# A change to a kernel

A Trainium2 kernel in raw Bass. Each change is traced through the code before it is run; then its result is given, and at the end why.

## The inputs

From the reference program:

~~~python
kernel_name = 'mk_seq_postln_d1_jaxref_r8_70a0e4'
~~~

The reference program's inputs, by name, type and shape:

~~~text
L0_attn_states: float32 [8, 256, 128]
L0_attn_Wq: float32 [128, 1024]
L0_attn_bq: float32 [1024]
L0_attn_Wk: float32 [128, 1024]
L0_attn_bk: float32 [1024]
L0_attn_Wv: float32 [128, 1024]
L0_attn_bv: float32 [1024]
L0_attn_Wo: float32 [1024, 128]
L0_attn_bo: float32 [128]
L0_ffn_centroids: float32 [8, 128]
L0_ffn_ln_g: float32 [8, 128]
L0_ffn_ln_b: float32 [8, 128]
L0_ffn_w1: float32 [8, 512, 128]
L0_ffn_b1: float32 [8, 512]
L0_ffn_w2: float32 [8, 128, 512]
L0_ffn_b2: float32 [8, 128]
~~~

## The kernel

This version passes the check below. Parts that the changes do not touch are left out, as marked.

~~~python
import math
from contextlib import ExitStack
import concourse.bass as bass
from concourse import mybir
from concourse.alu_op_type import AluOpType as ALU
ACT = mybir.ActivationFunctionType
AX = mybir.AxisListType
F32 = mybir.dt.float32
F32R = mybir.dt.float32r
BF16 = mybir.dt.bfloat16
F16 = mybir.dt.float16
I32 = mybir.dt.int32
U32 = mybir.dt.uint32
P = 128
EPS = 1e-5
BLOCK_TILES = 4
# ... lines 17 to 23 stand in the diff
VALUE_FACTOR = 4096.0
def value_units(k):
    if k < 0:
        return (0, 1)
    if k < 5:
        return ((2, 3), (4,), (5,), (6,), (7, 8))[k]
    return (k + 4,)
def bank_plan(groups):
    last = groups // 8 - 1
    plan = [("q", 0), ("k", 0)] + [("v", m) for m in value_units(-1)]
    for k in range(groups):
        if k + 1 < groups:
            plan += [("q", k + 1), ("k", k + 1)]
# ... lines 37 to 54 stand in the diff
def attention_moe(nc, x, Wq, bq, Wk, bk, Wv, bv, Wo, bo, cen, ln_g, ln_b, w1, b1, w2, b2, out):
    B, S, D = x.shape
    HD = Wq.shape[1]
    E, F, _ = w1.shape
    N = B * S
    DH = 64
    C = HD // P
    BLOCKS = N // BLOCK
    FK = F // P
# ... lines 64 to 67 left out
    assert (S, D, DH * 2, C, BLOCK) == (2 * P, P, P, 8, 2 * S)
    slots = nc.dram_tensor("slots", [SLOTS, ROW], F32, kind="Internal").ap()
    x_rows = x.rearrange("b s d -> (b s) d")
    out_rows = out.rearrange("b s d -> (b s) d")
    with ExitStack() as ctx:
        def sb(name, shape, dt=F32):
            return ctx.enter_context(nc.sbuf_tensor(name, shape, dt))
        def sem(name):
            return ctx.enter_context(nc.semaphore(name))
        ps_scores = ctx.enter_context(nc.psum_tensor("ps_scores", [P, 3, 512], F32))
        ps_ctx = ctx.enter_context(nc.psum_tensor("ps_ctx", [P, 2, 512], F32))
        ps_work = ctx.enter_context(nc.psum_tensor("ps_work", [P, WORK_BANKS, 512], F32))
        ps_proj = ctx.enter_context(nc.psum_tensor("ps_proj", [P, 512], F32))
        EX = BLOCK_TILES * DV
        beside = ps_ctx[:, :, EX:EX + P]
        beside_aff = ps_ctx[:, 0, EX + P:EX + P + BLOCK_TILES * E]
        beside_rank = ps_ctx[:, 1, EX + P:EX + P + BLOCK_TILES * E]
        ps_down = [ps_scores[:, 2, 0:D], ps_proj[:, 0:D]]
        ident = sb("ident", [P, P])
        before = sb("before", [P, P], BF16)
# ... lines 88 to 98 left out
        b2_all = sb("b2_all", [P, E, D])
        x_all = sb("x_all", [P, N // P, D])
        xT_hi = sb("xT_hi", [P, 2, BLOCK], F32R)
        xT_lo = sb("xT_lo", [P, 2, BLOCK], F32R)
# ... lines 103 to 105 left out
        qT, kT, v32 = (w2T[:, n * 2 * BLOCK:(n + 1) * 2 * BLOCK].rearrange("p (a c) -> p a c", a=2) for n in range(3))
        v_hi = sb("v_hi", [P, BLOCK_TILES, 2 * C, DV], F16)
        v_lo = sb("v_lo", [P, BLOCK_TILES, 2 * C, DH], F16)
        p_hi = sb("p_hi", [P, 2, 3 * BLOCK], F16)
        p_lo = sb("p_lo", [P, 2, 3 * BLOCK], F16)
        log_factor = sb("log_factor", [P, 1])
        probs = sb("probs", [P, 2, 3 * BLOCK])
        rden = sb("rden", [P, 2, BLOCK_TILES, 1])
        ctxn = sb("ctxn", [P, 2, BLOCK_TILES, 2, DH])
        cT_hi = sb("cT_hi", [P, 2, BLOCK], F32R)
        cT_lo = sb("cT_lo", [P, 2, BLOCK], F32R)
        aT = sb("aT", [P, BLOCK])
        bv_row = sb("bv_row", [1, HD])
# ... lines 119 to 129 stand in the diff
        top_at = sb("top_at", [P, BLOCK_TILES, 8], U32)
        top_f = sb("top_f", [P, BLOCK_TILES, 1])
        exp_neg = sb("exp_neg", [P, BLOCK_TILES, 1])
        exp_one = sb("exp_one", [P, BLOCK_TILES, 1])
        chosen = sb("chosen", [P, BLOCK_TILES, E], BF16)
# ... lines 135 to 140 left out
        token_f = sb("token_f", [P, BLOCK_TILES, 1])
        w1n = sb("w1n", [P, E * FK, D])
# ... lines 143 to 156 left out
        table = sb("table", [P, 2, -(-TILES // 4) * 4], I32)
# ... lines 158 to 164 left out
        xx = over_weights(0, RING, D)
        fin = over_weights(0, RING, D)
        xg = over_weights(1, LOADS, ROW)
        nrm = over_weights(1, 2, D)
        hin = over_weights(1, 2, P)
        hT = over_weights(1, 2, FK * P)
        fy = over_weights(1, 2, D)
        fz = over_weights(1, 2, D)
# ... lines 173 to 200 left out
        work_filled = [sem(f"work_filled{b}") for b in range(WORK_BANKS)]
        work_drained = [sem(f"work_drained{b}") for b in range(WORK_BANKS)]
# ... lines 203 to 205 left out
        probs_masked = sem("probs_masked")
        p_hi_ready = sem("p_hi_ready")
        probs_ready = sem("probs_ready")
        v_split = sem("v_split")
        ctx_ready = sem("ctx_ready")
# ... lines 211 to 217 stand in the diff
        var_ready = sem("var_ready")
# ... lines 219 to 225 stand in the diff
        seen_ready = sem("seen_ready")
        slot_ready = sem("slot_ready")
        scatter_begun = sem("scatter_begun")
        scattered = sem("scattered")
# ... lines 230 to 237 left out
        nrm_ready = sem("nrm_ready")
# ... lines 239 to 247 left out
        GROUPS = 8 * BLOCKS
        plan = bank_plan(GROUPS)
        slots_of = slot_plan(BLOCKS)
        slots_before = [sum(len(v) for at, v in slots_of.items() if at < k) for k in range(GROUPS + 1)]
        place_in_plan = {what: at for at, what in enumerate(plan)}
        def work(kind, n):
            at = place_in_plan[(kind, n)]
            return at % WORK_BANKS, at // WORK_BANKS + 1
        def wait(eng, s, value):
            if value > 0:
                eng.wait_ge(s, value)
# ... lines 259 to 269 left out
        def _(sp):
# ... lines 271 to 291 left out
            for n in range(4):
                sp.dma_start(view[:, n * per:(n + 1) * per, :],
                             fill[:].unsqueeze(1).broadcast_to([P, per, ROW])).then_inc(slots_filled, 16)
# ... lines 295 to 301 left out
            def load_rows(j):
                if j >= LOADS:
                    sp.wait_ge(stored[j % LOADS], 16 * (j // LOADS))
                sp.dma_start(xg[:, j % LOADS, :], slots[bass.ds(rows[j], P), :]).then_inc(slots_loaded[j % LOADS], 16)
# ... lines 306 to 308 left out
            sp.wait_ge(scattered, 16 * BLOCKS * BLOCK_TILES)
# ... lines 310 to 316 left out
        def _(pool):
            count = [0]
            def link(ins):
                count[0] += 1
                ins.then_inc(pool_step, 1)
                pool.wait_ge(pool_step, count[0])
# ... lines 323 to 328 left out
            link(pool.iota(fill[:].bitcast(I32)[:, TOKEN:TOKEN + 1], pattern=[[0, 1]], base=N, channel_multiplier=1))
# ... lines 330 to 337 left out
            pool.iota(token_f[:], pattern=[[P, BLOCK_TILES]], base=0, channel_multiplier=1, allow_small_or_imprecise_dtypes=True)
            link(pool.memset(upto[:], 1.0))
            link(pool.affine_select(out=upto[:], in_=upto[:], compare_op=ALU.is_ge, fill=0.0, base=0,
                                    pattern=[[1, E], [-1, E]], channel_multiplier=0))
            link(pool.memset(v_hi[:, :, :, DH:DV], VALUE_FACTOR))
# ... lines 343 to 348 stand in the diff
            def mask(g, par):
                for part, (start, end, step) in enumerate(((0, 2 * BLOCK, S), (2 * BLOCK, 3 * BLOCK, P))):
                    pool.wait_ge(exp_done, 2 * g + part + 1)
# ... lines 352 to 381 stand in the diff
                pool.wait_ge(fin_ready, j + 1)
                pool.indirect_dma_start(out_rows, bass.IndirectOffsetOnAxis(
                    ap=xg.bitcast(U32)[:, j % LOADS, TOKEN:TOKEN + 1], axis=0), fin[:, j % RING, :], None,
                    bounds_check=N - 1, oob_is_err=False).then_inc(stored[j % LOADS], 16)
# ... lines 386 to 388 left out
        def _(act):
            def tanh_qk(g):
                for kind, dst, base in (("q", qT, BQ), ("k", kT, BK)):
                    b, n = work(kind, g)
                    act.wait_ge(work_filled[b], n)
                    act.activation(dst[:, g % 2, :], ps_work[:, b, :], ACT.Tanh,
                                   bias=small[:, base + g % 8:base + g % 8 + 1]).then_inc(work_drained[b], 1)
            def tanh_v(m):
                b, n = work("v", m)
                act.wait_ge(work_filled[b], n)
                wait(act, v_split, m - 1)
                act.activation(v32[:, m % 2, :], ps_work[:, b, :], ACT.Tanh).then_inc(work_drained[b], 1)
            def exp_scores(g):
                act.wait_ge(scores_ready, g + 1)
                ps = ps_scores[:].rearrange("p b c -> p (b c)")
                for cols in (slice(0, 2 * BLOCK), slice(2 * BLOCK, 3 * BLOCK)):
                    act.activation(probs[:, g % 2, cols], ps[:, cols], ACT.Exp, scale=DH ** -0.5,
                                   bias=log_factor[:]).then_inc(exp_done, 1)
            def high_probs(g):
                for part, cols in enumerate((slice(0, 2 * BLOCK), slice(2 * BLOCK, 3 * BLOCK))):
                    act.wait_ge(probs_masked, 2 * g + part + 1)
                    act.copy(p_hi[:, g % 2, cols], probs[:, g % 2, cols]).then_inc(p_hi_ready, 1)
            def high_ctx(g):
                b, n = work("ctxT", g)
                act.wait_ge(work_filled[b], n)
                act.copy(cT_hi[:, g % 2, :], ps_work[:, b, :]).then_inc(cT_hi_ready, 1)
# ... lines 415 to 427 stand in the diff
                act.copy(w_hi[n][:, h * HALF:(h + 1) * HALF], stage[:, at:at + HALF]).then_inc(w_hi_ready[n][h], 1)
            act.wait_ge(memset_done, 1)
            act.dma_start(small_rows[BQ:BQ + C, :], bq.rearrange("(c p) -> c p", p=P)).then_inc(qk_bias_loaded, 16)
            act.dma_start(small_rows[BK:BK + C, :], bk.rearrange("(c p) -> c p", p=P)).then_inc(qk_bias_loaded, 16)
            for row, n, src in ((BO, 1, bo.rearrange("(c p) -> c p", p=P)), (B1, E * FK, b1.rearrange("e (k p) -> (e k) p", p=P)),
                                (LG, E, ln_g), (LB, E, ln_b), (CEN, E, cen)):
                act.dma_start(small_rows[row:row + n, :], src).then_inc(small_loaded, 16)
# ... lines 435 to 437 left out
            act.copy(small[:, 0:2 * C], ps_ctx[:, 0, 0:2 * C]).then_inc(small_ready, 1)
# ... lines 439 to 446 left out
            act.copy(small[:, 2 * C:SMALL], ps_ctx[:, 1, 2 * C:SMALL]).then_inc(small_ready, 1)
            act.wait_ge(small_ready, 2)
            for k in range(GROUPS):
# ... lines 450 to 454 left out
                    tanh_qk(k + 1)
                if k == 1:
                    act.wait_ge(wout_loaded, 16)
                    act.copy(w_hi[3][:], stage[:, 3 * HD:4 * HD]).then_inc(wout_hi_ready, 1)
# ... lines 459 to 466 stand in the diff
                if k == 0:
# ... lines 468 to 474 stand in the diff
                act.wait_ge(turned, n + 1)
                dst = wbv[:, n, 0:F] if n < E else w2T[:, (n - E) * F:(n - E + 1) * F]
                act.copy(dst, ps_scores[:, n % 3, :]).then_inc(turn_drained, 1)
# ... lines 478 to 489 stand in the diff
                    act.activation(hT[:, j % 2, k * P:(k + 1) * P], ps_scores[:, j % 2, k * P:(k + 1) * P], ACT.Relu,
                                   bias=wst[:, j % RING, F + k:F + k + 1]).then_inc(hT_ready, 1)
            def twice(j):
                act.wait_ge(slots_loaded[j % LOADS], 16 * (j // LOADS + 1))
                act.mul(xx[:, j % RING, :], xg[:, j % LOADS, 0:D], 2.0).then_inc(twice_ready, 1)
# ... lines 495 to 504 left out
        def _(dve):
            links = [0]
            def link(ins):
                links[0] += 1
                ins.then_inc(dve_step, 1)
                dve.wait_ge(dve_step, links[0])
            def low_weights(n, h):
                at = n * HD + h * HALF
                dve.wait_ge(w_hi_ready[n][h], 1)
                dve.tensor_tensor(w_lo[n][:, h * HALF:(h + 1) * HALF], stage[:, at:at + HALF],
                                  w_hi[n][:, h * HALF:(h + 1) * HALF],
                                  ALU.subtract).then_inc((wq_split, wk_split, wv_split)[n], 1)
            def split_bv(h):
                cols = slice(h * HALF, (h + 1) * HALF)
                link(dve.tensor_copy(bv_parts[0:1, cols], bv_row[:, cols]))
                dve.tensor_tensor(bv_parts[32:33, cols], bv_row[:, cols], bv_parts[0:1, cols],
                                  ALU.subtract).then_inc(bv_split, 1)
            def split_xT(blk, src, cols):
                link(dve.tensor_copy(xT_hi[:, blk % 2, cols], src))
                return dve.tensor_tensor(xT_lo[:, blk % 2, cols], src, xT_hi[:, blk % 2, cols], ALU.subtract)
            def split_first_xT():
                dve.wait_ge(small_turned, 1)
                split_xT(0, ps_proj[:], slice(0, BLOCK)).then_inc(xT_split, 2)
            def split_xT_beside(blk, h):
                src = beside
                hi, lo = (w[:, blk % 2, h * 2 * P:(h + 1) * 2 * P].rearrange("p (a c) -> p a c", a=2)
                          for w in (xT_hi, xT_lo))
                link(dve.tensor_copy(hi, src))
                dve.tensor_tensor(lo, src, hi, ALU.subtract).then_inc(beside_drained, 1)
                dve.sem_inc(xT_split, 1)
            def normalise(g):
                dve.wait_ge(ctx_ready, g + 1)
                c = ps_ctx[:, :, 0:BLOCK_TILES * DV].rearrange("p h (t e) -> p h t e", e=DV)
                link(dve.reciprocal(rden[:], c[:, :, :, DH:DV]))
                dve.tensor_tensor(ctxn[:, g % 2].rearrange("p t h d -> p h t d"), c[:, :, :, 0:DH],
                                  rden[:].broadcast_to([P, 2, BLOCK_TILES, DH]), ALU.mult).then_inc(ctx_normed, 1)
            def low_probs(g, part):
                cols = (slice(0, 2 * BLOCK), slice(2 * BLOCK, 3 * BLOCK))[part]
                dve.wait_ge(p_hi_ready, 2 * g + part + 1)
                dve.tensor_tensor(p_lo[:, g % 2, cols], probs[:, g % 2, cols], p_hi[:, g % 2, cols],
                                  ALU.subtract).then_inc(probs_ready, 1)
            def split_v(m):
                b, n = work("v", m)
                t, heads = m % 4, slice(m % 8 // 4 * C, (m % 8 // 4 + 1) * C)
                dve.wait_ge(work_drained[b], n)
                src, hi = v32[:, m % 2, :].rearrange("p (h d) -> p h d", d=DH), v_hi[:, t, heads, 0:DH]
                link(dve.tensor_scalar(hi, src, VALUE_FACTOR, None, ALU.mult))
                dve.scalar_tensor_tensor(out=v_lo[:, t, heads, :], in0=src, scalar=VALUE_FACTOR, in1=hi,
                                         op0=ALU.mult, op1=ALU.subtract).then_inc(v_split, 1)
            def low_ctx(g):
                b, n = work("ctxT", g)
                dve.wait_ge(cT_hi_ready, g + 1)
                dve.tensor_tensor(cT_lo[:, g % 2, :], ps_work[:, b, :], cT_hi[:, g % 2, :],
                                  ALU.subtract).then_inc(work_drained[b], 1)
            def stats_of(tiles):
                for t in tiles:
                    last = dve.bn_stats(stats[:, t, :], y[:, t, :])
                return last
            def moments():
# ... lines 564 to 570 stand in the diff
                dve.sem_inc(beside_drained, 1)
                link(stats_of((2 * h, 2 * h + 1)))
                if h == 1:
                    moments()
            def residual_1(blk):
                b, n = work("attn", blk)
                dve.wait_ge(work_filled[b], n)
                dve.tensor_tensor(y[:].rearrange("p t d -> p (t d)"), ps_work[:, b, :],
                                  x_all[:, blk * BLOCK_TILES:(blk + 1) * BLOCK_TILES, :].rearrange("p t d -> p (t d)"),
                                  ALU.add).then_inc(work_drained[b], 1)
                dve.wait_ge(work_drained[b], n)
# ... lines 582 to 627 stand in the diff
            def take_ranks_beside(blk):
                add_region(beside_rank)
                dve.sem_inc(beside_drained, 1)
            def take_ranks(blk):
                b, n = work("rank", blk)
                dve.wait_ge(work_filled[b], n)
# ... lines 634 to 644 stand in the diff
                dve.tensor_scalar(token_f[:], token_f[:], float(BLOCK), None, ALU.add)
                if blk < BLOCKS - 1:
                    link(dve.tensor_reduce(block_sum[:], chosen[:].rearrange("p t e -> p e t"), AX.X, ALU.add))
                    dve.tensor_tensor(seen[:].unsqueeze(2), seen[:].unsqueeze(2), block_sum[:], ALU.add).then_inc(seen_ready, 1)
            dve.wait_ge(small_ready, 1)
            split_first_xT()
            low_weights(0, 0)
            low_weights(1, 0)
# ... lines 653 to 661 left out
            dve.tensor_copy(cenT[:], small[:, CEN:CEN + E])
            dve.memset(seen[:], 0.0).then_inc(seen_ready, 1)
            def drain_beside(k):
                for kind, b, h in slots_of.get(k, ()):
                    if kind == "xT":
# ... lines 667 to 674 stand in the diff
                        take_ranks_beside(b)
            dve.wait_ge(x_loaded[1], 16)
            for k in range(GROUPS):
                i, s = k % 8, k // 8
# ... lines 679 to 690 left out
                    low_weights(1, 1)
                if k == 1:
                    dve.wait_ge(wout_hi_ready, 1)
                    dve.tensor_tensor(w_lo[3][:], stage[:, 3 * HD:4 * HD], w_hi[3][:], ALU.subtract).then_inc(wout_split, 1)
# ... lines 695 to 722 stand in the diff
            link(dve.tensor_copy(n_e[:], ps_work[:, b, 0:E]))
            link(dve.tensor_tensor(over[:], n_e[:].unsqueeze(2).broadcast_to([P, E, 16]),
                                   thresholds[:].unsqueeze(1).broadcast_to([P, E, 16]), ALU.is_gt))
            link(dve.tensor_reduce(tiles_e[:].unsqueeze(2), over[:], AX.X, ALU.add))
            link(dve.tensor_tensor(ends8[:], upto[:], tiles_e[:].unsqueeze(1).broadcast_to([P, E, E]), ALU.mult))
            link(dve.tensor_reduce(ends[:].unsqueeze(2), ends8[:], AX.X, ALU.add))
            link(dve.tensor_tensor(past[:], tile_ids[:].unsqueeze(2).broadcast_to([P, TILES, E]),
                                   ends[:].unsqueeze(1).broadcast_to([P, TILES, E]), ALU.is_ge))
            dve.tensor_reduce(exp_of[:].unsqueeze(2), past[:], AX.X, ALU.add)
            link(dve.tensor_tensor(past_t[:], past[:], tiles_e[:].unsqueeze(1).broadcast_to([P, TILES, E]), ALU.mult))
            link(dve.tensor_reduce(skipped[:].unsqueeze(2), past_t[:], AX.X, ALU.add))
            link(dve.tensor_tensor(row_of[:], tile_ids[:], skipped[:], ALU.subtract))
            link(dve.tensor_scalar(row_of2[:], row_of[:], float(P), None, ALU.mult))
            dve.tensor_scalar(table[:, 0, 0:TILES], exp_of[:], float(E - 1), None, ALU.min)
            link(dve.scalar_tensor_tensor(out=table[:, 1, 0:TILES], in0=exp_of[:], scalar=float(N), in1=row_of2[:],
                                          op0=ALU.mult, op1=ALU.add))
            dve.sem_inc(table_ready, 1)
# ... lines 740 to 747 stand in the diff
                dve.wait_ge(wst_loaded[j % RING], 16 * (j // RING + 1))
                dve.tensor_scalar(hin[:, p, :], ps_work[:, p, 0:P], w[:, F + FK:F + FK + 1],
                                  w[:, F + FK + 1:F + FK + 2], ALU.mult, ALU.add).then_inc(hin_ready, 1)
            dve.wait_ge(table_ready, 1)
            experts = table_row(0, mybir.EngineType.DVE, E - 1)
            def add_b2(j):
                e = experts[j]
                dve.wait_ge(f_filled, j + 1)
                dve.tensor_tensor(fy[:, j % 2, :], ps_down[j % 2],
                                  b2_all[:].rearrange("p e d -> p (e d)")[:, bass.ds(e * D, D)],
                                  ALU.add).then_inc(f_drained, 1)
            def residual(j):
                dve.wait_ge(f_drained, j + 1)
                dve.wait_ge(twice_ready, j + 1)
                dve.scalar_tensor_tensor(out=fz[:, j % 2, :], in0=fy[:, j % 2, :],
                                         scalar=xg[:, j % LOADS, ALPHA:ALPHA + 1], in1=xx[:, j % RING, :],
                                         op0=ALU.mult, op1=ALU.add).then_inc(fz_ready, 1)
            def stats_out(j):
                dve.wait_ge(fz_ready, j + 1)
                dve.bn_stats(st3[:, j % 2, :], fz[:, j % 2, :]).then_inc(st3_ready, 1)
            def moments_out(j):
                dve.wait_ge(st3_ready, j + 1)
                dve.bn_aggr(mv3[:, j % 2, :], st3[:, j % 2, :]).then_inc(mvout_ready, 1)
            def inverse_out(j):
                dve.wait_ge(sdout_ready, j + 1)
                dve.reciprocal(rs3[:, j % 2, :], sd3[:, j % 2, :]).then_inc(rs3_ready, 1)
            def norm_out(j):
# ... lines 775 to 778 left out
                dve.tensor_scalar(fin[:, j % RING, :], fz[:, p, :], mv3[:, p, 0:1], rs3[:, p, :], ALU.subtract,
                                  ALU.mult).then_inc(fin_ready, 1)
# ... lines 781 to 786 left out
        def _(pe):
            def fill_work(kind, n):
                b, n = work(kind, n)
                wait(pe, work_drained[b], n - 1)
                return b
            def drained(kind, n):
                b, n = work(kind, n)
                pe.wait_ge(work_drained[b], n)
            def transposes(b, tiles):
                for t in range(BLOCK_TILES):
                    last = pe.transpose(ps_work[:, b, t * P:(t + 1) * P], tiles[t], ident[:])
                last.then_inc(work_filled[b], 1)
# ... lines 799 to 806 left out
            def project_qk(g):
                blk, i = g // 8, g % 8
                if i == 0:
                    pe.wait_ge(xT_split, 2 * (blk + 1))
                for w, kind in enumerate(("q", "k")):
                    if g in (0, 4):
                        pe.wait_ge((wq_split, wk_split)[w], 1 + g // 4)
                    b = fill_work(kind, g)
                    cols = slice(i * P, (i + 1) * P)
                    product3(ps_work[:, b, :], (w_hi[w][:, cols], w_lo[w][:, cols]),
                             (xT_hi[:, blk % 2, :], xT_lo[:, blk % 2, :])).then_inc(work_filled[b], 1)
            def project_v(m):
# ... lines 819 to 824 left out
                if m % 8 == 0:
                    pe.wait_ge(xT_split, 2 * (blk + 1))
                b = fill_work("v", m)
                toks, cols = slice(t * P, (t + 1) * P), slice(half * 512, (half + 1) * 512)
                pe.matmul(ps_work[:, b, :], ones_rows[:], bv_parts[:, cols], start=True, stop=False)
                product3(ps_work[:, b, :], (xT_hi[:, blk % 2, toks], xT_lo[:, blk % 2, toks]),
                         (w_hi[2][:, cols], w_lo[2][:, cols]), start=False).then_inc(work_filled[b], 1)
            def scores(g):
                drained("k", g)
# ... lines 834 to 851 left out
            def contexts(g):
# ... lines 853 to 856 left out
                wait(pe, beside_drained, slots_before[g + 1])
                wait(pe, ctx_normed, g)
                for bb in range(2):
                    for hh in range(2):
                        h = 2 * pair + hh
                        first, second = hh * BLOCK + bb * S, 2 * BLOCK + hh * S + bb * P
                        for qt, kt, at in ((0, 0, first), (1, 0, first + P), (1, 1, second)):
# ... lines 864 to 867 left out
                            last = pe.matmul(o, p_lo[:, par, cols], v_hi[:, tok, h, :], start=False,
                                             stop=(kt == qt))
                for kind, b, h in slots_of.get(g + 1, ()):
                    last = write_beside(kind, b, h)
                last.then_inc(ctx_ready, 1)
            def turn_ctx(g):
                pe.wait_ge(ctx_normed, g + 1)
                b = fill_work("ctxT", g)
                transposes(b, [ctxn[:, g % 2, t].rearrange("p h d -> p (h d)") for t in range(BLOCK_TILES)])
            def project_out(g):
# ... lines 878 to 880 left out
                if c == 0:
                    wait(pe, proj_drained, blk)
                drained("ctxT", g)
                cols = slice(c * P, (c + 1) * P)
                last = product3(ps_proj[:], (w_hi[3][:, cols], w_lo[3][:, cols]),
                                (cT_hi[:, g % 2, :], cT_lo[:, g % 2, :]), start=(c == 0), stop=(c == C - 1))
                if c == C - 1:
                    last.then_inc(proj_filled, 1)
            def two_beside(tiles):
                for n, tile in enumerate(tiles):
                    last = pe.transpose(beside[:, n, :], tile, ident[:])
                return last
            def write_beside(kind, blk, h):
                if kind == "xT":
                    if blk == 1 and h == 0:
                        pe.wait_ge(x_loaded[1], 16)
                    return two_beside([x_all[:, blk * BLOCK_TILES + 2 * h + n, :] for n in range(2)])
# ... lines 898 to 915 stand in the diff
                pe.matmul(o, ones[:], seen[:].unsqueeze(1).broadcast_to([P, BLOCK_TILES, E]), start=False, stop=False)
                for t in range(BLOCK_TILES - 1):
                    later = BLOCK_TILES - 1 - t
                    last = pe.matmul(o[:, (t + 1) * E:], ones[:], chosen[:, t:t + 1, :].broadcast_to([P, later, E]),
                                     start=False, stop=(later == 1))
                return last
            def turn_attn(blk):
# ... lines 923 to 937 stand in the diff
                pe.wait_ge(chosen_ready, blk + 1)
                pe.wait_ge(seen_ready, blk + 1)
                b = fill_work("rank", blk)
                ranks(ps_work[:, b, 0:BLOCK_TILES * E]).then_inc(work_filled[b], 1)
# ... lines 942 to 968 left out
            def turn_weights(n):
                pe.wait_ge(exp_done, 2 * GROUPS)
                if n >= 3:
                    pe.wait_ge(turn_drained, n - 2)
                for k in range(FK):
                    src = w1n[:, n * FK + k, :] if n < E else w2n[:, n - E, k * P:(k + 1) * P]
                    last = pe.transpose(ps_scores[:, n % 3, k * P:(k + 1) * P], src, ident[:])
                last.then_inc(turned, 1)
# ... lines 977 to 1000 stand in the diff
            pe.matmul(ps_work[:, b, 0:E], ones[:], seen[:], start=True, stop=False)
# ... lines 1002 to 1007 stand in the diff
                    pe.wait_ge(hin_ready, j - 1)
                pe.transpose(ps_work[:, j % 2, 0:P], nrm[:, j % 2, :], ident[:]).then_inc(nT_filled, 1)
            def up(j):
                pe.wait_ge(hin_ready, j + 1)
                if j >= 2:
                    pe.wait_ge(hT_ready, FK * (j - 1))
                for k in range(FK):
                    last = pe.matmul(ps_scores[:, j % 2, k * P:(k + 1) * P], wst[:, j % RING, k * P:(k + 1) * P],
                                     hin[:, j % 2, :], start=True, stop=True)
                last.then_inc(h_filled, 1)
            def down(j):
# ... lines 1019 to 1022 left out
                for k in range(FK):
                    last = pe.matmul(ps_down[j % 2], hT[:, j % 2, k * P:(k + 1) * P],
                                     w2T[:, bass.ds(e * F + k * P, D)], start=(k == 0), stop=(k == FK - 1))
                last.then_inc(f_filled, 1)
# ... lines 1027 to 1040 left out
def kernel(**inputs):
# ... lines 1042 to 1047 left out
    for name in _INS:
        a = _np.ascontiguousarray(inputs[name])
        arrays[f"in_{name}_dram"] = a
        args.append(nc.dram_tensor(f"in_{name}_dram", a.shape, _mybir.dt.from_np(a.dtype), kind="ExternalInput").ap())
    for i, (shape, dtype) in enumerate(_OUTS):
        dt = _mybir.dt.from_np(_np.dtype(dtype))
        args.append(nc.dram_tensor(f"out_{i}_dram", shape, dt, kind="ExternalOutput").ap())
# ... lines 1055 to 1058 left out
~~~

## The check

Each version is built for the chip and then run in the instruction-level simulator with its race detector on. The run must end, and the outputs must be finite and agree with the reference within bounds. A version can fail by a data race, a semaphore race, a deadlock, NaN or inf, wrong values, a read of memory that it has not written, or a refusal by the build. The simulator fills memory that was never written with NaN and refuses most reads of bytes that still belong to an earlier tile.

## Change 1, to the kernel above

~~~diff
--- before.py
+++ after.py
@@ -17,7 +17,7 @@
 BLOCK = BLOCK_TILES * P
 PAD_TILES = 8
 ROW = P + 4
-ALPHA, TOKEN, MEAN, RSTD = P, P + 1, P + 2, P + 3
+ALPHA, TOKEN, RSTD = P, P + 1, P + 2
 LOADS = 12
 RING = 4
 PROB_FACTOR = 16.0
@@ -37,18 +37,17 @@
         if k >= 2:
             plan.append(("ctxT", k - 2))
         plan += [("v", m) for m in value_units(k) if m < groups]
-    return plan + [("ctxT", groups - 2), ("aff", last - 1), ("rank", last - 1), ("ctxT", groups - 1), ("attn", last),
-                   ("x1T", last), ("aff", last), ("rank", last), ("count", 0)]
+    return plan + [("ctxT", groups - 2), ("ctxT", groups - 1), ("attn", last),
+                   ("aff", last), ("rank", last), ("count", 0)]
 def slot_plan(blocks):
-    plan = {}
+    plan = {3: [("csum", 0, None)]}
     for b in range(blocks):
         for h in range(2):
             if b >= 1:
-                plan.setdefault(8 * (b - 1) + 1 + h, []).append(("xT", b, h))
+                plan.setdefault(8 * (b - 1) + 5 + h, []).append(("xT", b, h))
             plan.setdefault(8 * (b + 1) + 3 + h, []).append(("attn", b, h))
-            plan.setdefault(8 * (b + 1) + 6 + h, []).append(("x1T", b, h))
-        plan.setdefault(8 * (b + 2), []).append(("aff", b, None))
-        plan.setdefault(8 * (b + 2) + 1, []).append(("rank", b, None))
+        plan.setdefault(8 * (b + 1) + 5, []).append(("aff", b, None))
+        plan.setdefault(8 * (b + 1) + 7, []).append(("rank", b, None))
     return {k: v for k, v in plan.items() if k < 8 * blocks}
 WORK_BANKS = 2
 WARM_MATMULS = 14
@@ -119,11 +118,17 @@
         y = sb("y", [P, BLOCK_TILES, D])
         stats = sb("stats", [P, BLOCK_TILES, 6])
         mv = sb("mv", [P, BLOCK_TILES, 2])
-        var_eps = sb("var_eps", [P, BLOCK_TILES, 1])
-        minus_half = sb("minus_half", [P, BLOCK_TILES, 1])
-        rstd = sb("rstd", [P, BLOCK_TILES, 1])
+        squares = sb("squares", [P, 2, BLOCK_TILES, 1])
+        roots = sb("roots", [P, 2, BLOCK_TILES, 1])
+        rvar = sb("rvar", [P, BLOCK_TILES, 1])
+        inner = sb("inner", [P, BLOCK_TILES, 1])
+        minus_half = sb("minus_half", [P, 2, BLOCK_TILES, 1])
+        ones32 = sb("ones32", [P, P])
+        csum = sb("csum", [P, E])
+        mean_part = sb("mean_part", [P, BLOCK_TILES, E])
+        gate = sb("gate", [P, BLOCK_TILES, 1])
         pay = sb("pay", [P, BLOCK_TILES, ROW])
-        x1T = sb("x1T", [P, BLOCK])
+        yT = sb("yT", [P, BLOCK])
         cenT = sb("cenT", [P, E])
         aff = sb("aff", [P, BLOCK_TILES, E])
         top = sb("top", [P, BLOCK_TILES, 8])
@@ -211,7 +216,10 @@
         ctx_normed = sem("ctx_normed")
         beside_drained = sem("beside_drained")
         xT_split = sem("xT_split")
-        x1T_copied = sem("x1T_copied")
+        yT_ready = sem("yT_ready")
+        xsum_ready = sem("xsum_ready")
+        aff_taken = sem("aff_taken")
+        pay_ready = sem("pay_ready")
         cT_hi_ready = sem("cT_hi_ready")
         proj_filled = sem("proj_filled")
         proj_drained = sem("proj_drained")
@@ -219,7 +227,6 @@
         rstd_ready = sem("rstd_ready")
         mvout_ready = sem("mvout_ready")
         sdout_ready = sem("sdout_ready")
-        x1_ready = sem("x1_ready")
         top_ready = sem("top_ready")
         expneg_ready = sem("expneg_ready")
         chosen_ready = sem("chosen_ready")
@@ -343,6 +350,7 @@
             link(pool.memset(log_factor[:], math.log(PROB_FACTOR)))
             link(pool.memset(pay[:], 0.0))
             link(pool.memset(minus_half[:], -0.5))
+            link(pool.memset(ones32[:], 1.0))
             link(pool.memset(eps[:], EPS))
             link(pool.memset(ones_rows[:].bitcast(F32), 1.0))
             pool.nop().then_inc(consts_ready, 1)
@@ -352,30 +360,41 @@
                     v = probs[:, par, start:end].rearrange("p (n q) -> p n q", q=step)[:, :, 0:P]
                     pool.affine_select(out=v, in_=v, compare_op=ALU.is_ge, fill=0.0, base=0,
                                        pattern=[[0, 4], [1, P]], channel_multiplier=-1).then_inc(probs_masked, 1)
-            def root(b, inner):
-                pool.wait_ge(var_ready, 2 * b + inner + 1)
-                pool.tensor_tensor(pay[:, :, RSTD:RSTD + 1] if inner else rstd[:], var_eps[:], minus_half[:],
-                                   ALU.pow).then_inc(rstd_ready, 1)
+            def root(b):
+                pool.wait_ge(var_ready, b + 1)
+                pool.tensor_tensor(roots[:], squares[:], minus_half[:], ALU.pow).then_inc(rstd_ready, 1)
+            def sum_xT(b):
+                wait(pool, aff_taken, b)
+                pool.wait_ge(xT_split, 2 * (b + 1))
+                pool.tensor_tensor(yT[:], xT_hi[:, b % 2, :].bitcast(F32), xT_lo[:, b % 2, :].bitcast(F32),
+                                   ALU.add).then_inc(xsum_ready, 1)
+            def add_attn(b):
+                pool.wait_ge(xsum_ready, b + 1)
+                pool.wait_ge(proj_drained, b + 1)
+                pool.tensor_tensor(yT[:], yT[:], aT[:], ALU.add).then_inc(yT_ready, 1)
             def scatter(b, t):
                 if b == 0 and t == 0:
                     pool.wait_ge(slots_filled, 64)
                 pool.wait_ge(slot_ready, b + 1)
+                pool.wait_ge(pay_ready, b + 1)
                 pool.indirect_dma_start(slots, bass.IndirectOffsetOnAxis(ap=slot_i[:, t:t + 1], axis=0),
                                         pay[:, t, :], None, bounds_check=SLOTS - 1,
                                         oob_is_err=False).then_inc(scattered, 16)
             for k in range(GROUPS):
                 i, s = k % 8, k // 8
                 mask(k, k % 2)
+                if s >= 1 and i == 2:
+                    sum_xT(s - 1)
+                if s >= 1 and i == 3:
+                    add_attn(s - 1)
                 if s >= 1 and i == 4:
-                    root(s - 1, 0)
-                if s >= 1 and i == 5:
-                    root(s - 1, 1)
-                if s >= 2 and 1 <= i <= 4:
-                    scatter(s - 2, i - 1)
+                    root(s - 1)
+                if s >= 2 and i < BLOCK_TILES:
+                    scatter(s - 2, i)
+            sum_xT(BLOCKS - 1)
             for t in range(BLOCK_TILES):
                 scatter(BLOCKS - 2, t)
-            root(BLOCKS - 1, 0)
-            root(BLOCKS - 1, 1)
+            root(BLOCKS - 1)
             for t in range(BLOCK_TILES):
                 scatter(BLOCKS - 1, t)
             for j in range(TILES):
@@ -415,13 +434,9 @@
             def tanh_out(b):
                 act.wait_ge(proj_filled, b + 1)
                 act.activation(aT[:], ps_proj[:], ACT.Tanh, bias=small[:, BO:BO + 1]).then_inc(proj_drained, 1)
-            def copy_x1T(blk):
-                b, n = work("x1T", blk)
-                act.wait_ge(work_filled[b], n)
-                act.copy(x1T[:], ps_work[:, b, :]).then_inc(work_drained[b], 1)
             def exp_gate(blk):
                 act.wait_ge(top_ready, blk + 1)
-                act.activation(exp_neg[:], top[:, :, 0:1], ACT.Exp, scale=-1.0).then_inc(expneg_ready, 1)
+                act.activation(exp_neg[:], gate[:], ACT.Exp, scale=-1.0).then_inc(expneg_ready, 1)
             def high_weights(n, h):
                 at = n * HD + h * HALF
                 act.wait_ge(wqkv_loaded[n][h], 16)
@@ -459,8 +474,8 @@
                 if k >= 2:
                     high_ctx(k - 2)
                 high_probs(k)
-                if s >= 2 and i == 1:
-                    exp_gate(s - 2)
+                if s >= 1 and i == 6:
+                    exp_gate(s - 1)
                 for m in value_units(k):
                     if m < GROUPS:
                         tanh_v(m)
@@ -468,7 +483,6 @@
                     high_weights(0, 1)
                     high_weights(1, 1)
             high_ctx(GROUPS - 2)
-            exp_gate(BLOCKS - 2)
             high_ctx(GROUPS - 1)
             wbv = wb[:].rearrange("p (e c) -> p e c", e=E)
             def drain_turned(n):
@@ -478,12 +492,11 @@
             for n in range(5):
                 drain_turned(n)
             tanh_out(BLOCKS - 1)
-            for n in range(5, 11):
-                drain_turned(n)
-            copy_x1T(BLOCKS - 1)
-            for n in range(11, 16):
+            for n in range(5, 14):
                 drain_turned(n)
             exp_gate(BLOCKS - 1)
+            for n in range(14, 16):
+                drain_turned(n)
             def relu(j):
                 act.wait_ge(h_filled, j + 1)
                 for k in range(FK):
@@ -564,7 +577,14 @@
                 for t in range(BLOCK_TILES):
                     last = dve.bn_aggr(mv[:, t, :], stats[:, t, :])
                 link(last)
-                dve.tensor_scalar(var_eps[:], mv[:, :, 1:2], EPS, None, ALU.add).then_inc(var_ready, 1)
+                var = mv[:, :, 1:2]
+                link(dve.tensor_scalar(squares[:, 0], var, EPS, None, ALU.add))
+                dve.reciprocal(rvar[:], squares[:, 0])
+                link(dve.scalar_tensor_tensor(out=inner[:], in0=squares[:, 0], scalar=EPS, in1=var, op0=ALU.mult,
+                                              op1=ALU.add))
+                dve.tensor_tensor(squares[:, 1], inner[:], rvar[:], ALU.mult).then_inc(var_ready, 1)
+                link(dve.tensor_tensor(mean_part[:], mv[:, :, 0:1].broadcast_to([P, BLOCK_TILES, E]),
+                                       csum[:].unsqueeze(1).broadcast_to([P, BLOCK_TILES, E]), ALU.mult))
             def residual_beside(blk, h):
                 at = blk * BLOCK_TILES + 2 * h
                 link(dve.tensor_tensor(y[:, 2 * h:2 * h + 2, :], beside, x_all[:, at:at + 2, :], ALU.add))
@@ -582,46 +602,39 @@
                 link(stats_of(range(BLOCK_TILES)))
                 moments()
             def layer_norm_1(blk):
-                dve.wait_ge(rstd_ready, 2 * blk + 1)
+                dve.wait_ge(rstd_ready, blk + 1)
                 wait(dve, scattered, 16 * BLOCK_TILES * blk)
                 for t in range(BLOCK_TILES):
-                    last = dve.tensor_scalar(pay[:, t, 0:D], y[:, t, :], mv[:, t, 0:1], rstd[:, t, :],
-                                             ALU.subtract, ALU.mult)
-                last.then_inc(x1_ready, 1)
-            def inner_stats(blk):
-                dve.wait_ge(x1_ready, blk + 1)
-                for t in range(BLOCK_TILES):
-                    last = dve.bn_stats(stats[:, t, :], pay[:, t, 0:D])
-                link(last)
-                for t in range(BLOCK_TILES):
-                    last = dve.bn_aggr(mv[:, t, :], stats[:, t, :])
-                link(last)
-                dve.tensor_copy(pay[:, :, MEAN:MEAN + 1], mv[:, :, 0:1])
-                dve.tensor_scalar(var_eps[:], mv[:, :, 1:2], EPS, None, ALU.add).then_inc(var_ready, 1)
-            def copy_x1T_beside(blk, h):
-                link(dve.tensor_copy(x1T[:, h * 2 * P:(h + 1) * 2 * P].rearrange("p (a c) -> p a c", a=2), beside))
+                    dve.tensor_scalar(pay[:, t, 0:D], y[:, t, :], mv[:, t, 0:1], roots[:, 0, t, :],
+                                      ALU.subtract, ALU.mult)
+                dve.tensor_copy(pay[:, :, RSTD:RSTD + 1], roots[:, 1])
+            def take_csum():
+                link(dve.tensor_copy(csum[:], beside_aff[:, 0:E]))
                 dve.sem_inc(beside_drained, 1)
-                dve.sem_inc(x1T_copied, 1)
+            def subtract_mean(src):
+                link(dve.tensor_tensor(aff[:], src.rearrange("p (t e) -> p t e", e=E), mean_part[:], ALU.subtract))
             def take_aff_beside(blk):
-                link(dve.tensor_copy(aff[:].rearrange("p t e -> p (t e)"), beside_aff))
+                subtract_mean(beside_aff)
                 dve.sem_inc(beside_drained, 1)
+                dve.sem_inc(aff_taken, 1)
             def take_aff(blk):
                 b, n = work("aff", blk)
                 dve.wait_ge(work_filled[b], n)
-                dve.tensor_copy(aff[:].rearrange("p t e -> p (t e)"),
-                                ps_work[:, b, 0:BLOCK_TILES * E]).then_inc(work_drained[b], 1)
-                dve.wait_ge(work_drained[b], n)
+                subtract_mean(ps_work[:, b, 0:BLOCK_TILES * E])
+                dve.sem_inc(work_drained[b], 1)
             def choose(blk):
                 for t in range(BLOCK_TILES):
                     last = dve.max(top[:, t, :], aff[:, t, :])
-                last.then_inc(top_ready, 1)
-                dve.wait_ge(top_ready, blk + 1)
+                link(last)
                 for t in range(BLOCK_TILES):
                     last = dve.max_index(top_at[:, t, :], top[:, t, :], aff[:, t, :])
                 link(last)
                 link(dve.tensor_copy(top_f[:], top_at[:, :, 0:1]))
                 dve.tensor_tensor(chosen[:], expert_ids[:].unsqueeze(1).broadcast_to([P, BLOCK_TILES, E]),
                                   top_f[:].broadcast_to([P, BLOCK_TILES, E]), ALU.is_equal).then_inc(chosen_ready, 1)
+            def scale_gate(blk):
+                dve.wait_ge(rstd_ready, blk + 1)
+                dve.tensor_tensor(gate[:], top[:, :, 0:1], roots[:, 0], ALU.mult).then_inc(top_ready, 1)
             def add_region(src):
                 link(dve.tensor_tensor(slot8[:], src.rearrange("p (t e) -> p t e", e=E),
                                        region[:].unsqueeze(1).broadcast_to([P, BLOCK_TILES, E]), ALU.add))
@@ -634,11 +647,11 @@
                 add_region(ps_work[:, b, 0:BLOCK_TILES * E])
                 dve.sem_inc(work_drained[b], 1)
             def place(blk):
-                dve.wait_ge(rstd_ready, 2 * blk + 2)
                 dve.wait_ge(expneg_ready, blk + 1)
                 link(dve.tensor_scalar(exp_one[:], exp_neg[:], 1.0, None, ALU.add))
                 dve.reciprocal(pay[:, :, ALPHA:ALPHA + 1], exp_one[:])
-                dve.tensor_copy(pay[:].bitcast(I32)[:, :, TOKEN:TOKEN + 1], token_f[:])
+                dve.tensor_copy(pay[:].bitcast(I32)[:, :, TOKEN:TOKEN + 1], token_f[:]).then_inc(pay_ready, 1)
+            def place_slots(blk):
                 link(dve.tensor_tensor(slot8c[:], slot8[:], chosen[:], ALU.mult))
                 link(dve.tensor_reduce(slot_f[:], slot8c[:], AX.X, ALU.add))
                 dve.tensor_copy(slot_i[:].unsqueeze(2), slot_f[:]).then_inc(slot_ready, 1)
@@ -667,8 +680,8 @@
                         split_xT_beside(b, h)
                     elif kind == "attn":
                         residual_beside(b, h)
-                    elif kind == "x1T":
-                        copy_x1T_beside(b, h)
+                    elif kind == "csum":
+                        take_csum()
                     elif kind == "aff":
                         take_aff_beside(b)
                     else:
@@ -695,28 +708,28 @@
                 if s >= 1 and i == 4:
                     layer_norm_1(s - 1)
                 if s >= 1 and i == 5:
-                    inner_stats(s - 1)
-                if s >= 2 and i == 0:
-                    choose(s - 2)
-                if s >= 2 and i == 1:
-                    place(s - 2)
+                    choose(s - 1)
+                    scale_gate(s - 1)
+                if s >= 1 and i == 7:
+                    place(s - 1)
+                    place_slots(s - 1)
             normalise(GROUPS - 1)
-            take_aff(BLOCKS - 2)
-            choose(BLOCKS - 2)
             low_ctx(GROUPS - 2)
-            take_ranks(BLOCKS - 2)
             low_ctx(GROUPS - 1)
-            place(BLOCKS - 2)
             wbv = wb[:].rearrange("p (e c) -> p e c", e=E)
             dve.tensor_copy(wbv[:, :, F:F + FK], small[:, B1:B1 + E * FK].rearrange("p (e k) -> p e k", e=E))
             dve.tensor_copy(wbv[:, :, F + FK:F + FK + 1], small[:, LG:LG + E].unsqueeze(2))
             dve.tensor_copy(wbv[:, :, F + FK + 1:F + FK + 2], small[:, LB:LB + E].unsqueeze(2))
+            dve.wait_ge(xsum_ready, BLOCKS)
+            dve.wait_ge(proj_drained, BLOCKS)
+            dve.tensor_tensor(yT[:], yT[:], aT[:], ALU.add).then_inc(yT_ready, 1)
             residual_1(BLOCKS - 1)
-            layer_norm_1(BLOCKS - 1)
-            inner_stats(BLOCKS - 1)
             take_aff(BLOCKS - 1)
             choose(BLOCKS - 1)
+            layer_norm_1(BLOCKS - 1)
+            scale_gate(BLOCKS - 1)
             take_ranks(BLOCKS - 1)
+            place_slots(BLOCKS - 1)
             place(BLOCKS - 1)
             b, n = work("count", 0)
             dve.wait_ge(work_filled[b], n)
@@ -740,8 +753,8 @@
             def norm_in(j):
                 q = j % LOADS
                 dve.wait_ge(slots_loaded[q], 16 * (j // LOADS + 1))
-                dve.tensor_scalar(nrm[:, j % 2, :], xg[:, q, 0:D], xg[:, q, MEAN:MEAN + 1], xg[:, q, RSTD:RSTD + 1],
-                                  ALU.subtract, ALU.mult).then_inc(nrm_ready, 1)
+                dve.tensor_scalar(nrm[:, j % 2, :], xg[:, q, 0:D], xg[:, q, RSTD:RSTD + 1], None,
+                                  ALU.mult).then_inc(nrm_ready, 1)
             def scale_in(j):
                 p, w = j % 2, wst[:, j % RING, :]
                 dve.wait_ge(nT_filled, j + 1)
@@ -898,18 +911,17 @@
                 if kind == "attn":
                     pe.wait_ge(proj_drained, blk + 1)
                     return two_beside([aT[:, t * P:(t + 1) * P] for t in (2 * h, 2 * h + 1)])
-                if kind == "x1T":
-                    pe.wait_ge(x1_ready, blk + 1)
-                    return two_beside([pay[:, t, 0:D] for t in (2 * h, 2 * h + 1)])
+                if kind == "csum":
+                    return pe.matmul(beside_aff[:, 0:E], ones32[:], cenT[:], start=True, stop=True)
                 if kind == "aff":
-                    pe.wait_ge(x1T_copied, 2 * (blk + 1))
+                    pe.wait_ge(yT_ready, blk + 1)
                     return affinities(beside_aff)
                 pe.wait_ge(chosen_ready, blk + 1)
                 pe.wait_ge(seen_ready, blk + 1)
                 return ranks(beside_rank)
             def affinities(o):
                 for t in range(BLOCK_TILES):
-                    last = pe.matmul(o[:, t * E:(t + 1) * E], x1T[:, t * P:(t + 1) * P], cenT[:], start=True, stop=True)
+                    last = pe.matmul(o[:, t * E:(t + 1) * E], yT[:, t * P:(t + 1) * P], cenT[:], start=True, stop=True)
                 return last
             def ranks(o):
                 pe.matmul(o, before[:], chosen[:].rearrange("p t e -> p (t e)"), start=True, stop=False)
@@ -923,15 +935,8 @@
                 pe.wait_ge(proj_drained, blk + 1)
                 b = fill_work("attn", blk)
                 transposes(b, [aT[:, t * P:(t + 1) * P] for t in range(BLOCK_TILES)])
-            def turn_x1(blk):
-                pe.wait_ge(x1_ready, blk + 1)
-                b = fill_work("x1T", blk)
-                transposes(b, [pay[:, t, 0:D] for t in range(BLOCK_TILES)])
             def last_affinities(blk):
-                if blk == BLOCKS - 1:
-                    drained("x1T", blk)
-                else:
-                    pe.wait_ge(x1T_copied, 2 * (blk + 1))
+                pe.wait_ge(yT_ready, blk + 1)
                 b = fill_work("aff", blk)
                 affinities(ps_work[:, b, 0:BLOCK_TILES * E]).then_inc(work_filled[b], 1)
             def last_ranks(blk):
@@ -977,24 +982,19 @@
             turn_ctx(GROUPS - 2)
             project_out(GROUPS - 3)
             contexts(GROUPS - 1)
-            last_affinities(BLOCKS - 2)
             pe.wait_ge(wffn_loaded, 48)
             for n in range(0, 3):
                 turn_weights(n)
             project_out(GROUPS - 2)
-            last_ranks(BLOCKS - 2)
             turn_ctx(GROUPS - 1)
             for n in range(3, 5):
                 turn_weights(n)
             project_out(GROUPS - 1)
             turn_weights(5)
             turn_attn(BLOCKS - 1)
-            for n in range(6, 12):
-                turn_weights(n)
-            turn_x1(BLOCKS - 1)
-            turn_weights(12)
+            turn_weights(6)
             last_affinities(BLOCKS - 1)
-            for n in range(13, 16):
+            for n in range(7, 13):
                 turn_weights(n)
             last_ranks(BLOCKS - 1)
             b = fill_work("count", 0)
@@ -1002,6 +1002,8 @@
             for t in range(BLOCK_TILES):
                 last = pe.matmul(ps_work[:, b, 0:E], ones[:], chosen[:, t, :], start=False, stop=(t == BLOCK_TILES - 1))
             last.then_inc(work_filled[b], 1)
+            for n in range(13, 16):
+                turn_weights(n)
             def turn_n(j):
                 pe.wait_ge(nrm_ready, j + 1)
                 if j >= 2:
~~~

### Trace

1. The hunks, in order:
- Row layout: MEAN is dropped and RSTD moves to P+2.
- `bank_plan`: the tail loses aff/rank of `last - 1` and x1T.
- `slot_plan`: adds csum at slot 3. xT moves from 8(b-1)+1+h to 8(b-1)+5+h, aff to 8(b+1)+5, rank to 8(b+1)+7, and x1T goes.
- Buffers: `squares`, `roots`, `rvar`, `inner`, `ones32`, `csum`, `mean_part`, `gate` and `yT` are new.
- Semaphores: `yT_ready`, `xsum_ready`, `aff_taken` and `pay_ready` are new; `x1T_copied` and `x1_ready` go.
- Pool: sets `ones32`; gains a two-part `root`, `sum_xT` and `add_attn`; scatter moves.
- ACT: `copy_x1T` goes and `exp_gate` reads `gate`.
- DVE: new moments, `subtract_mean`, `scale_gate` and `place_slots`; a new tail.
- PE: csum matmul, affinities from `yT`, reordered tail.

2. Row layout. `norm_in` multiplies by RSTD alone. With y normalised by its own mean, x1 has mean zero, so the second mean is zero. For variance v, inner variance is v/(v+EPS), and adding EPS gives (v+EPS(v+EPS))/(v+EPS). `inner` = squares0*EPS + v, multiplied by `rvar`, gives exactly that. The algebra closes. `rvar` is written two instructions before its use, with a link wait on the intervening instruction.

3. csum. `contexts(2)` writes slot 3: `pe.matmul(beside_aff[:, 0:E], ones32[:], cenT[:], start=True, stop=True)`. Its start clears bits in bank 0, but the context groups of that call are already complete. `cenT` is copied by DVE before its loop, and `contexts(2)` waits `ctx_normed` 2, a DVE increment issued later, after several linked waits. `ones32` is set before `consts_ready`. The first moments run at slot 12, after `take_csum` at slot 3. Closed.

4. Slot collisions. Slot 13 holds aff(0) and xT(2,0). These use columns EX+P onward and EX to EX+P, so they are disjoint. Each drain increments `beside_drained` once, matching `slots_before`. Closed.

5. The xT move. Question: is block 1's xT needed before slots 5 and 6? Who reads `xT_hi[:, 1]` first?
The readers on PE are `project_qk` and `project_v`. `project_qk(8)` belongs to step 7 by `plan += [("q", k + 1), ("k", k + 1)]`, after slot 6, so it closes.
For `project_v`, `value_units(-1)` = (0, 1), then k=0: (2,3), k=1: 4, k=2: 5, k=3: 6, k=4: (7, 8), k=5: 9. A block has eight units: `t, heads = m % 4, slice(m % 8 // 4 * C, ...)` covers 4 tiles by 2 head halves. Unit 8 is thus block 1, tile 0, heads 0 to 7. It is projected in step 4.

6. The wait on unit 8 is `if m % 8 == 0: pe.wait_ge(xT_split, 2 * (blk + 1))`. The line naming blk is left out, but eight units per block, `m < groups` with groups = 8*BLOCKS, and the same blk selecting `xT_hi[:, blk % 2, toks]` fix it at 1. The wait is for `xT_split` 4.
The increments are `split_first_xT` with 2, then one for each `split_xT_beside`. The values 3 and 4 come from drains of xT(1,0) and xT(1,1).
Before the change those sat in slots 1 and 2, written by `contexts(0)` and `contexts(1)`, ahead of step 4. Now they are slots 8*0+5 = 5 and 6, written by `contexts(4)` and `contexts(5)` through `for kind, b, h in slots_of.get(g + 1, ())`.

7. Question: the PE main loop is left out, so could it issue `contexts(5)` ahead of `project_v(8)`? The ACT stream tests this without it. `contexts(5)` needs `p_hi` of group 5, from `high_probs(5)`. ACT performs that in its step k = 5, since `high_probs(k)` is followed by `for m in value_units(k): ... tanh_v(m)`. Step 4 therefore ends with `tanh_v(7)` and `tanh_v(8)`. `tanh_v(8)` does `act.wait_ge(work_filled[b], n)` for the bank of v8, and only `project_v(8)` gives that fill.
The chain is: `project_v(8)` waits `xT_split` 4; that waits the drain of slot 6; that waits `contexts(5)`; that waits `high_probs(5)`; ACT sits at `tanh_v(8)`; that waits `project_v(8)`. The cycle closes whatever the PE order.
Even slot 5 alone is past it in the plan order: the closing sequence `turn_ctx(GROUPS - 2)`, `contexts(GROUPS - 1)` shows `contexts(k - 1)` in step k, so `contexts(4)` is step 5.

8. Middle and last trips: for b=2 the slots are 13 and 14, while v16 is in step 12 (m = k + 4). The same inversion repeats for every later block. The first, in step 4, already stops the run. No other printed line increments `xT_split`, and Pool, new to `xT_split`, only waits on it.

9. Pool `sum_xT(b)` at step 8(b+1)+2 reads `xT_hi[:, b % 2]`. xT(b+2,0) overwrites that buffer at slot 8(b+1)+5. Is the read ordered with the overwrite? Pool then runs `mask` for the following group, and DVE's later normalise needs those masked probabilities. By slot 8(b+1)+5, `contexts(8(b+1)+4)` depends on Pool masks issued after `sum_xT`. The first instance of this lies beyond step 4 and is not met.

10. `yT` rewrite: `wait(pool, aff_taken, b)` orders it after the previous block's affinities. `add_attn` waits `xsum_ready` and `proj_drained`. The tail's DVE add waits both at BLOCKS, and `sum_xT(BLOCKS - 1)` precedes the last scatters, so no second cycle appears there.

11. Tail banks: the plan is ctxT, ctxT, attn, aff, rank, count. PE fills in that order and DVE drains in it. `place_slots` before `place` in the tail is covered, because scatter waits both `slot_ready` and `pay_ready`. Closed.

12. Weighing: the cycle in steps 5 to 7 involves only fixed program order and semaphore counts, comes in the first block and holds on every schedule. The remaining new accesses come later and look ordered. The forecast is that PE halts at value unit 8 with `xT_split` at 2, ACT halts at `tanh_v(8)`, and the run never ends.

Verdict before the run: it deadlocks (chance of passing: 5 in 100).

### Result

The version deadlocked.

~~~text
DeadlockException: Deadlock detected!
simulate(): machine quiescent with 23 timeline(s) still parked — deadlock:
  core 0 I-1764: parked on SemWait { wait: SyncWait { sync_type: semaphore, id: 137, ant_name: Some("work_drained1"), wait_mode: sem_ge_imm, wait_value: Some(12), wait_reg: None }, receive_overhead_ns: 7 }
  core 0 I-3429: parked on SemWait { wait: SyncWait { sync_type: semaphore, id: 148, ant_name: Some("xT_split"), wait_mode: sem_ge_imm, wait_value: Some(4), wait_reg: None }, receive_overhead_ns: 12 }
  core 0 I-537: parked on SemWait { wait: SyncWait { sync_type: semaphore, id: 140, ant_name: Some("exp_done"), wait_mode: sem_ge_imm, wait_value: Some(11), wait_reg: None }, receive_overhead_ns: 35 }
[cut]
~~~

## Trying a fix

Steps 5 to 7 found this. `xT_split` 4 is PE's wait before v8; v8 has plan place 23, so `work_drained1` 12 is DVE's `split_v(8)`; `exp_done` 11 is Pool's `mask(5, ...)`. ACT's line is cut. Slots 1 and 2 must return, with `sum_xT` ordered before their overwrite.

~~~diff
--- before.py
+++ after.py
@@ -45,5 +45,5 @@
         for h in range(2):
             if b >= 1:
-                plan.setdefault(8 * (b - 1) + 5 + h, []).append(("xT", b, h))
+                plan.setdefault(8 * (b - 1) + 1 + h, []).append(("xT", b, h))
             plan.setdefault(8 * (b + 1) + 3 + h, []).append(("attn", b, h))
         plan.setdefault(8 * (b + 1) + 5, []).append(("aff", b, None))
@@ -384,5 +384,5 @@
                 i, s = k % 8, k // 8
                 mask(k, k % 2)
-                if s >= 1 and i == 2:
+                if s >= 1 and i == 0:
                     sum_xT(s - 1)
                 if s >= 1 and i == 3:
@@ -540,4 +540,5 @@
                 split_xT(0, ps_proj[:], slice(0, BLOCK)).then_inc(xT_split, 2)
             def split_xT_beside(blk, h):
+                wait(dve, xsum_ready, blk - 1)
                 src = beside
                 hi, lo = (w[:, blk % 2, h * 2 * P:(h + 1) * 2 * P].rearrange("p (a c) -> p a c", a=2)
~~~

Slots 1 and 2 supply `xT_split` 4 before v8, and do not meet csum or attn columns. Block b+2 reuses block b's buffer from slot 8(b+1)+1; the DVE wait for `xsum_ready` b+1 protects Pool's read, now in step 8(b+1). That read needs only `aff_taken` from slot 8b+5, so no new cycle is expected. The main risk is a later fault hidden by the first, in the new moments, the tail or numerical agreement. Chance of passing: 80 in 100.

The patched version produced NaN or inf.

~~~text
output 0 (8, 256, 128): relative error nan (under 2e-2 is asked for); farthest at (6, 0, 0): nan for -0.05585677549242973; 65536 of 262144 elements are not finite
~~~

### A second try, on top of the first

The first deadlock is gone; a fault it hid now shows. The 65536 elements equal one block, 512 tokens by 128 columns, and (6, 0, 0) is token 1536, the first of the last of four blocks. `place_slots` kept the line that adds `BLOCK` to `token_f`, while `place` copies `token_f` into TOKEN. The loop calls `place` first, but the change's tail calls `place_slots(BLOCKS - 1)` first. The last block therefore carries tokens 2048 to 2559 instead of 1536 to 2047. The final `indirect_dma_start` has `bounds_check=N - 1` and `oob_is_err=False`, so these rows are dropped and their output keeps the NaN fill. TOKEN must be taken before the addition. Swapping the two tail calls supplies that in the loop's order, with no new instruction or semaphore.

~~~diff
--- before.py
+++ after.py
@@ -731,6 +731,6 @@
             scale_gate(BLOCKS - 1)
             take_ranks(BLOCKS - 1)
+            place(BLOCKS - 1)
             place_slots(BLOCKS - 1)
-            place(BLOCKS - 1)
             b, n = work("count", 0)
             dve.wait_ge(work_filled[b], n)
~~~

The last block's TOKEN values become 1536 to 2047, so its rows are stored. DVE now waits for `expneg_ready` before computing slots. ACT's last `exp_gate` needs `top_ready`, already incremented, and weight turn 13, which PE reaches after ranks and count; neither needs `slot_ready`, so no cycle forms. Pool still waits for both increments. The other three blocks came out finite, leaving mainly a small risk of wrong values. Chance of passing: 91 in 100.

The patched version passed the check.

The patched version passed; it was not run on a chip. Both faults are cured. The run did not test the swap without the first patch, or the `xsum_ready` wait alone. The first forecast's "needs only `aff_taken`" is false: `sum_xT` also waits for `xT_split` 2(b+1). That the new DVE wait closes no cycle rests partly on the PE and DVE loop lines that are left out; the runs, which did not deadlock, bear it out. The swap gives up computing the last slots before `expneg_ready`. `place_slots` still advances `token_f`; that line belongs in `place`, after the TOKEN copy.

## Why change 1 failed

The deciding rule is the code's own semaphore counts and program order: a producer may not sit behind its consumer's output. Before the change, slots 1 and 2 protected unit 8. The second rule is that a counter may be advanced only after its reader has taken the old value; `place` once held both lines in that order. A chip would hang too at the first fault: the Trainium skill's page on debugging hangs lists unsatisfiable semaphore waits as a cause.

The trace in hindsight. The forecast of a deadlock was right, and steps 5 to 7 decided it.

Step 11 is false where it says "`place_slots` before `place` in the tail is covered". The two semaphores order the scatter, but not the copy of `token_f` against its advance. The first try's run showed this as one block of non-finite output, and the patched version passed with the two calls swapped. Step 12's "look ordered" inherits the slip. Its "come later" is false for the csum matmul, which `contexts(2)` issues before step 4 of the loop.

Step 6 inferred blk from printed code, because the line that sets it is left out; the parked wait for `xT_split` 4 settles it. The left-out PE main loop did not matter to the cycle.

To carry over. When a slot table moves a producer later, compare its new step with the earliest prefetched consumer (here value units run up to four groups ahead), on every in-order queue between them. When two helpers swap order, list the counters that one advances and the other reads.
